# A change to a kernel

A Trainium2 kernel in Tile for eight cores. Each change is traced through the code before it is run; then its result is given, and at the end why.

## The reference

~~~python
import numpy as np
import jax
import jax.numpy as jnp
def _softmax(x, axis=-1):
    return jax.nn.softmax(x, axis=axis)
def _gelu(x):
    return jax.nn.gelu(x, approximate=True)
def _silu(x):
    return jax.nn.silu(x)
def _sigmoid(x):
    return jax.nn.sigmoid(x)
def _layernorm(x, axis=-1, eps=1e-05):
    m = jnp.mean(x, axis=axis, keepdims=True)
    v = jnp.var(x, axis=axis, keepdims=True)
    return (x - m) / jnp.sqrt(v + eps)
def _scatter_add(tgt, idx, src, axis=0):
    return tgt.at[idx].add(src)
def _segment_sum(src, seg, n):
    return jax.ops.segment_sum(src, seg, n)
kernel_name = 'mk_seq_postln_d1_jaxref_r8_d2a7df'
def setup_float32(seed: int=0):
    np.random.seed(seed)
    _w = jnp.asarray
    def _L0_attn_setup():
        import jax, jax.numpy as jnp
        import numpy as np
        B, N, DIM = (2, 256, 128)
        H = 16
        HD = DIM // H
        key = jax.random.key(0)
        ks = jax.random.split(key, 4)
        x = jax.random.normal(ks[0], (B, N, DIM), dtype=jnp.float32)
        w_qkv = jax.random.normal(ks[1], (DIM, 3 * DIM), dtype=jnp.float32) / np.sqrt(DIM)
        w_proj = jax.random.normal(ks[2], (DIM, DIM), dtype=jnp.float32) / np.sqrt(DIM)
        b_proj = jax.random.normal(ks[3], (DIM,), dtype=jnp.float32) * 0.01
        return {'x': x, 'w_qkv': w_qkv, 'w_proj': w_proj, 'b_proj': b_proj}
    _L0_attn_in = _L0_attn_setup()
    def _L0_ffn_setup():
        import jax, jax.numpy as jnp
        import numpy as np
        D_MODEL = 128
        H_SHARED = 256
        H_ROUTED = 128
        N_EXPERTS = 8
        TOP_K = 2
        key = jax.random.key(0)
        ks = jax.random.split(key, 8)
        B, T = (2, 256)
        sc_d = 1.0 / np.sqrt(D_MODEL)
        sc_hs = 1.0 / np.sqrt(H_SHARED)
        sc_hr = 1.0 / np.sqrt(H_ROUTED)
        return {'x': jax.random.normal(ks[0], (B, T, D_MODEL), dtype=jnp.float32), 'router_w': jax.random.normal(ks[1], (N_EXPERTS, D_MODEL), dtype=jnp.float32) * sc_d, 'router_bias': jnp.zeros((N_EXPERTS,), dtype=jnp.float32), 'sw1': jax.random.normal(ks[2], (D_MODEL, H_SHARED), dtype=jnp.float32) * sc_d, 'sw3': jax.random.normal(ks[3], (D_MODEL, H_SHARED), dtype=jnp.float32) * sc_d, 'sw2': jax.random.normal(ks[4], (H_SHARED, D_MODEL), dtype=jnp.float32) * sc_hs, 'ew1': jax.random.normal(ks[5], (N_EXPERTS, D_MODEL, H_ROUTED), dtype=jnp.float32) * sc_d, 'ew2': jax.random.normal(ks[6], (N_EXPERTS, H_ROUTED, D_MODEL), dtype=jnp.float32) * sc_hr}
    _L0_ffn_in = _L0_ffn_setup()
    _d = {'L0_attn_x': _L0_attn_in['x'], 'L0_attn_w_qkv': _L0_attn_in['w_qkv'], 'L0_attn_w_proj': _L0_attn_in['w_proj'], 'L0_attn_b_proj': _L0_attn_in['b_proj'], 'L0_ffn_router_w': _L0_ffn_in['router_w'], 'L0_ffn_router_bias': _L0_ffn_in['router_bias'], 'L0_ffn_sw1': _L0_ffn_in['sw1'], 'L0_ffn_sw3': _L0_ffn_in['sw3'], 'L0_ffn_sw2': _L0_ffn_in['sw2'], 'L0_ffn_ew1': _L0_ffn_in['ew1'], 'L0_ffn_ew2': _L0_ffn_in['ew2']}
    _x0 = _d['L0_attn_x']
    _d['L0_attn_x'] = jax.random.normal(jax.random.fold_in(jax.random.key(0), 1), (8, 1024, 128), dtype=_x0.dtype)
    del _x0
    return _d
def reference_float32(L0_attn_x, L0_attn_w_qkv, L0_attn_w_proj, L0_attn_b_proj, L0_ffn_router_w, L0_ffn_router_bias, L0_ffn_sw1, L0_ffn_sw3, L0_ffn_sw2, L0_ffn_ew1, L0_ffn_ew2):
    def _L0_attn_ref(x, w_qkv, w_proj, b_proj):
        import jax, jax.numpy as jnp
        import numpy as np
        B, N, DIM = (2, 256, 128)
        H = 16
        HD = DIM // H
        b, n, c = x.shape
        scale = HD ** (-0.5)
        qkv = jnp.einsum('bnc,cd->bnd', x, w_qkv)
        qkv = qkv.reshape(b, n, 3, H, HD).transpose(2, 0, 3, 1, 4)
        q, k, v = (qkv[0], qkv[1], qkv[2])
        q = q * scale
        attn = jnp.einsum('bhnd,bhmd->bhnm', q, k)
        attn = jax.nn.softmax(attn, axis=-1)
        out = jnp.einsum('bhnm,bhmd->bhnd', attn, v)
        out = out.transpose(0, 2, 1, 3).reshape(b, n, c)
        return jnp.einsum('bnc,cd->bnd', out, w_proj) + b_proj
    def _L0_ffn_ref(x, router_w, router_bias, sw1, sw3, sw2, ew1, ew2):
        import jax, jax.numpy as jnp
        import numpy as np
        D_MODEL = 128
        H_SHARED = 256
        H_ROUTED = 128
        N_EXPERTS = 8
        TOP_K = 2
        B, T, C = x.shape
        xf = x.reshape(-1, C)
        shared_out = jax.nn.silu(xf @ sw1) * (xf @ sw3) @ sw2
        s = jax.nn.sigmoid((xf @ router_w.T).astype(jnp.float32))
        sel_scores = s + router_bias.astype(jnp.float32)
        _, topk_idx = jax.lax.top_k(sel_scores, TOP_K)
        s_sel = jnp.take_along_axis(s, topk_idx, axis=1)
        denom = s_sel.sum(axis=1, keepdims=True)
        gates = jnp.where(denom > 1e-09, s_sel / (denom + 1e-09), 1.0 / TOP_K).astype(x.dtype)
        one_hot = jax.nn.one_hot(topk_idx, N_EXPERTS, dtype=x.dtype)
        comb = jnp.einsum('nke,nk->ne', one_hot, gates)
        h = jax.nn.gelu(jnp.einsum('nd,edh->neh', xf, ew1), approximate=False)
        y = jnp.einsum('neh,ehd->ned', h, ew2)
        routed_out = jnp.einsum('ned,ne->nd', y, comb)
        return (shared_out + routed_out).reshape(B, T, C)
    x = L0_attn_x
    x = _layernorm(x + _L0_attn_ref(x, L0_attn_w_qkv, L0_attn_w_proj, L0_attn_b_proj), axis=-1)
    x = _layernorm(x + _L0_ffn_ref(x, L0_ffn_router_w, L0_ffn_router_bias, L0_ffn_sw1, L0_ffn_sw3, L0_ffn_sw2, L0_ffn_ew1, L0_ffn_ew2), axis=-1)
    return x
_drawn_inputs = setup_float32
def setup_float32(seed=0):
    import zlib
    import numpy as np
    out = dict(_drawn_inputs(seed))
    spreads = {'L0_ffn_router_bias': (0.0, 0.1)}
    factors = {}
    for name, (base, spread) in spreads.items():
        noise = np.random.default_rng([zlib.crc32(name.encode()), seed]).standard_normal(out[name].shape)
        drawn = base * np.exp(spread * noise) if base else spread * noise
        out[name] = jnp.asarray(drawn.astype(out[name].dtype))
    for name, factor in factors.items():
        out[name] = (out[name] * factor).astype(out[name].dtype)
    return out
def setup_inputs():
    return {k: jnp.asarray(v).astype(jnp.bfloat16) for k, v in setup_float32(0).items()}
def reference(**inputs):
    out = reference_float32(**{k: v.astype(jnp.float32) for k, v in inputs.items()})
    return jax.tree.map(lambda v: v.astype(jnp.bfloat16), out)
~~~

## The kernel

This version passes the check below. Lines that stand in the diff are not repeated here, as marked.

~~~python
import concourse.tile as tile
from concourse import bass, mybir
from concourse.masks import make_identity
from concourse.kernels.custom_comms.mesh import tile_mesh_allgather_device
BF = mybir.dt.bfloat16
F32 = mybir.dt.float32
I32 = mybir.dt.int32
I16 = mybir.dt.int16
ACTF = mybir.ActivationFunctionType
OP = mybir.AluOpType
ET = mybir.EngineType
# ... lines 12 to 18 stand in the diff
QS = (HD ** -0.5) * LOG2E * 128.0
# ... lines 20 to 25 stand in the diff
def kernel(tc, ins, outs):
    nc = tc.nc
    out = outs[0]
# ... lines 29 to 43 stand in the diff
        nc.scalar.dma_start(out=W[:], in_=ins["L0_attn_w_qkv"][:, :])
        nc.sync.dma_start(out=X[:, 4:8, :], in_=xr[:, 4:8, :])
        rw8 = cp.tile([8, 128], BF, name="rw8")
# ... lines 47 to 65 stand in the diff
        identf = cp.tile([128, 128], F32, name="identf")
        make_identity(nc, identf[:])
# ... lines 68 to 76 stand in the diff
        nc.gpsimd.memset(VB[:], PB)
        xT = cp.tile([128, 8, 128], BF, name="xT")
        xTf = xT[:].rearrange("c t p -> c (t p)")
        QT = cp.tile([128, 4, NT], BF, name="QT")
        Qd = cp.tile([128, NT], BF, name="Qd")
        KT = cp.tile([128, NT], BF, name="KT")
        hsel = cp.tile([128, 4], F32, name="hsel")
        nc.vector.tensor_reduce(
            out=hsel[:], in_=identf[:].rearrange("p (g j d) -> p j g d", g=4, j=4), axis=mybir.AxisListType.XY, op=OP.add)
        qsel = cp.tile([128, 1], F32, name="qsel")
        nc.vector.tensor_scalar(out=qsel[:], in0=hsel[:, 0:1], scalar1=QS, scalar2=None, op0=OP.mult)
        def xpose(hf, pool, tag):
            xps = pool.tile([128, 4, 128], BF, name="xps", tag=tag)
            for t in range(4):
                nc.tensor.transpose(xps[:, t, :], X[:, hf * 4 + t, :], ident[:])
            return xps
        def proj_qk(p, qk, half):
            nc.tensor.matmul(p, lhsT=W[:, qk * 128:qk * 128 + 128], rhs=xTf[:, half * 512:half * 512 + 512], start=True, stop=True)
        def misc_k1():
            p = psd.tile([128, 512], F32, name="k1", tag="d")
            proj_qk(p[:], 1, 1)
            nc.vector.tensor_copy(out=KT[:, 512:1024], in_=p[:])
        def mask_q(half, j0):
            c = slice(half * 512, half * 512 + 512)
            for j in range(j0, 4):
                nc.gpsimd.tensor_scalar(out=QT[:, j, c], in0=Qd[:, c], scalar1=hsel[:, j:j + 1], scalar2=1.0, op0=OP.mult, op1=OP.mult)
        def misc_q1():
            p = psd.tile([128, 512], F32, name="q1", tag="d")
# ... lines 105 to 114 stand in the diff
            nc.gpsimd.tensor_scalar(out=VB[:, k, :, 0:8], in0=Va[:, k, :, 0:8], scalar1=PB, scalar2=1.0, op0=OP.mult, op1=OP.mult)
        def misc_rw():
            rwp = psd.tile([128, 8], BF, name="rwp", tag="d")
            nc.tensor.transpose(rwp[:], rw8[:], ident[0:8, 0:8])
# ... lines 119 to 125 stand in the diff
            for t in range(n):
                nc.vector.bn_stats(out=st[:, t, :], in_=y[:, t, :])
            for t in range(n):
                nc.vector.bn_aggr(out=mv[:, t, :], in_=st[:, t, :])
# ... lines 130 to 140 stand in the diff
        def newbank(shape, dt, name):
# ... lines 142 to 193 stand in the diff
            nc.vector.tensor_tensor(out=sel[:], in0=s[:], in1=rbf[:].unsqueeze(1).to_broadcast([128, T, E]), op=OP.add)
# ... lines 195 to 274 stand in the diff
                nc.vector.tensor_copy(out=cts[:], in_=ctp[:])
                cbd = dr.tile([T * E, 128], BF, name="cbd" + sx)
# ... lines 277 to 305 stand in the diff
            b, j, kg, g = slot
            t0, T = BLOCKS[b]
            r, w = 4 // T, T * 128
            R = slice(32 * g, 32 * g + 32)
            for kk in range(r):
                kt = kg * r + kk
                nc.tensor.matmul(
                    dst[:, kk * w:kk * w + w], lhsT=KT[R, kt * 128:kt * 128 + 128],
                    rhs=QT[R, j, t0 * 128:t0 * 128 + w], start=True, stop=True)
        def dve_exp(td):
            ib = dp.tile([128, 512], I16, name="ib")
            nc.vector.tensor_scalar(out=ib[:], in0=td[:], scalar1=16256.0, scalar2=0.0, op0=OP.add, op1=OP.max)
            mb = dp.tile([128, 512], I16, name="mb")
            nc.vector.tensor_scalar(out=mb[:], in0=ib[:], scalar1=0x7F, scalar2=0x3F80, op0=OP.bitwise_and, op1=OP.bitwise_or)
            eb = dp.tile([128, 512], I16, name="eb")
            nc.vector.tensor_scalar(out=eb[:], in0=ib[:], scalar1=0x7F80, scalar2=None, op0=OP.bitwise_and)
            em = dp.tile([128, 512], BF, name="em")
            nc.vector.tensor_tensor(out=em[:], in0=ib[:].bitcast(BF), in1=mb[:].bitcast(BF), op=OP.mult)
            return [(VA, em), (VB, eb[:].bitcast(BF))]
        avt = {}
        cnt = {}
        need = {}
        def avs(items):
            for (b, j, kg, g), rhs_list in items:
                t0, T = BLOCKS[b]
                r, w = 4 // T, T * 128
                if (b, j) not in avt:
                    avt[(b, j)] = pav.tile([128, 512], F32, name="avt", tag="av")
                A = avt[(b, j)]
                for n, (V, P) in enumerate(rhs_list):
                    for kk in range(r):
                        c = cnt.get((b, j, g), 0)
                        cnt[(b, j, g)] = c + 1
                        first, final = c == 0, c == need[(b, j, g)] - 1
                        cw = w if first or final else 256
                        for c0 in range(0, w, cw):
                            nc.tensor.matmul(
                                A[32 * g:32 * g + 32, c0:c0 + cw], lhsT=V[:, kg * r + kk, 4 * g + j, :],
                                rhs=P[:, kk * w + c0:kk * w + c0 + cw],
                                start=first, stop=final, tile_position=(0, 32 * g))
        def finish_group(b, j):
            t0, T = BLOCKS[b]
            w = T * 128
            A = avt.pop((b, j))
            As = wp.tile([128, 512], BF, name="As")
            nc.vector.tensor_copy(out=As[:, 0:w], in_=A[:, 0:w])
            return As
        def finish_group2(b, j, As):
            t0, T = BLOCKS[b]
            tp = pav.tile([128, T, 4, 32], BF, name="tp", tag="av")
            for t in range(T):
                nc.tensor.transpose(tp[:, t, :, :].rearrange("p g d -> p (g d)"), As[:, t * 128:t * 128 + 128], ident[:])
            rec = wp.tile([128, T, 4, 1], F32, name="rec" + str(T))
            nc.vector.reciprocal(out=rec[:], in_=tp[:, :, :, 8:9])
            nc.vector.tensor_tensor(
                out=O[:, t0:t0 + T, :, :].rearrange("p t (g j) d -> p t j g d", j=4)[:, :, j], in0=tp[:, :, :, 0:8],
                in1=rec[:].to_broadcast([128, T, 4, 8]), op=OP.mult)
# ... lines 363 to 379 stand in the diff
                t = psa.tile([128, 3, 512], F32, name="sc", tag="s")
                for u, slot in enumerate(slots):
                    score(t[:, u, :], slot)
# ... lines 383 to 468 stand in the diff
                    same = [it for it in avq if it[1][0:2] == key]
                    avq = [it for it in avq if it[1][0:2] != key]
                    avs([(it[1], it[2]) for it in same])
# ... lines 472 to 492 stand in the diff
~~~

## The check

Each version is built for the chip and then run in the instruction-level simulator with its race detector on. The run must end, and the outputs must be finite and agree with the reference within bounds. A version can fail by a data race, a semaphore race, a deadlock, NaN or inf, wrong values, a read of memory that it has not written, or a refusal by the build. The simulator fills memory that was never written with NaN and refuses most reads of bytes that still belong to an earlier tile. Tile gives a tile its slot at its first write; tiles of one tag take their slots in the order in which the code first writes them, while other ready work may be reordered; a deadlock over slots is found when the kernel is built.

## Change 1, to the kernel above

~~~diff
--- before.py
+++ after.py
@@ -12,7 +12,7 @@
 NT = 1024
 H = 16
 HD = 8
-D = 128
+D_ = 128
 E = 8
 LOG2E = 1.4426950408889634
 LN2 = 0.6931471805599453
@@ -20,6 +20,8 @@
 ESC = LN2 / 128.0
 PA = 0.33203125
 PB = 0.66796875
+STEP = 1.335
+INF = 1.0e9
 BLOCKS = [(0, 4), (4, 2), (6, 2)]
 def input_shard_spec():
     return {"L0_attn_x": (("core_a", "core_b", "hbm"), None, None)}
@@ -29,15 +31,15 @@
     x = ins["L0_attn_x"]
     with (
         tc.sbuf_pool(name="const", bufs=1) as cp,
-        tc.sbuf_pool(name="pp", bufs=7) as pp,
-        tc.sbuf_pool(name="dp", bufs=4) as dp,
+        tc.sbuf_pool(name="pp", bufs=8) as pp,
+        tc.sbuf_pool(name="dp", bufs=6) as dp,
         tc.sbuf_pool(name="work", bufs=2) as wp,
         tc.psum_pool(name="psd", bufs=1) as psd,
         tc.psum_pool(name="pav", bufs=1) as pav,
         tc.tile_pool(name="dr", bufs=2, space=bass.MemoryType.DRAM) as dr,
-        tc.manual_schedule(engines={ET.PE, ET.Activation}),
+        tc.manual_schedule(engines={ET.PE, ET.Activation, ET.DVE}),
     ):
-        X = cp.tile([128, 8, D], BF, name="X")
+        X = cp.tile([128, 8, D_], BF, name="X")
         xr = x[0].rearrange("(p t) c -> p t c", t=8)
         W = cp.tile([128, 384], BF, name="W")
         nc.sync.dma_start(out=X[:, 0:4, :], in_=xr[:, 0:4, :])
@@ -47,19 +49,19 @@
         nc.sync.dma_start(out=rw8[:], in_=ins["L0_ffn_router_w"][:, :])
         rbias = cp.tile([128, 8], BF, name="rbias")
         nc.sync.dma_start(out=rbias[:], in_=ins["L0_ffn_router_bias"][:].unsqueeze(0).to_broadcast([128, 8]))
-        bproj = cp.tile([1, D], BF, name="bproj")
+        bproj = cp.tile([1, D_], BF, name="bproj")
         nc.sync.dma_start(out=bproj[:], in_=ins["L0_attn_b_proj"][:].unsqueeze(0))
-        Wp = cp.tile([128, D], BF, name="Wp")
+        Wp = cp.tile([128, D_], BF, name="Wp")
         nc.sync.dma_start(out=Wp[:], in_=ins["L0_attn_w_proj"][:, :])
         sw1 = cp.tile([128, 256], BF, name="sw1")
         nc.sync.dma_start(out=sw1[:], in_=ins["L0_ffn_sw1"][:, :])
         sw3 = cp.tile([128, 256], BF, name="sw3")
         nc.sync.dma_start(out=sw3[:], in_=ins["L0_ffn_sw3"][:, :])
-        sw2 = cp.tile([128, 2, D], BF, name="sw2")
+        sw2 = cp.tile([128, 2, D_], BF, name="sw2")
         nc.sync.dma_start(out=sw2[:], in_=ins["L0_ffn_sw2"].rearrange("(k p) d -> p k d", p=128))
         ew1 = cp.tile([128, E, 128], BF, name="ew1")
         nc.sync.dma_start(out=ew1[:], in_=ins["L0_ffn_ew1"].rearrange("e d h -> d e h"))
-        ew2 = cp.tile([128, E, D], BF, name="ew2")
+        ew2 = cp.tile([128, E, D_], BF, name="ew2")
         nc.sync.dma_start(out=ew2[:], in_=ins["L0_ffn_ew2"].rearrange("e h d -> h e d"))
         ident = cp.tile([128, 128], BF, name="ident")
         make_identity(nc, ident[:])
@@ -68,9 +70,9 @@
         ones1 = cp.tile([1, 128], BF, name="ones1")
         nc.vector.memset(ones1[:], 1.0)
         mhalf = cp.tile([128, 4], F32, name="mhalf")
-        nc.gpsimd.memset(mhalf[:], -0.5)
+        nc.vector.memset(mhalf[:], -0.5)
         Va = cp.tile([128, 8, H, 32], BF, name="Va")
-        nc.gpsimd.memset(Va[:], 1.0)
+        nc.vector.memset(Va[:], 1.0)
         VA = cp.tile([128, 8, H, 32], BF, name="VA")
         VB = cp.tile([128, 8, H, 32], BF, name="VB")
         nc.gpsimd.memset(VA[:], PA)
@@ -105,10 +107,12 @@
             proj_qk(p[:], 0, 1)
             nc.vector.tensor_scalar(out=Qd[:, 512:1024], in0=p[:], scalar1=QS, scalar2=None, op0=OP.mult)
             mask_q(1, 0)
-        def misc_v(hf):
+        def misc_v1():
             vps = psd.tile([128, 4, 128], F32, name="vps", tag="d")
             for t in range(4):
-                nc.tensor.matmul(vps[:, t, :], lhsT=xT[:, hf * 4 + t, :], rhs=W[:, 256:384], start=True, stop=True)
+                nc.tensor.matmul(vps[:, t, :], lhsT=xT[:, 4 + t, :], rhs=W[:, 256:384], start=True, stop=True)
+            evac_v(1, vps)
+        def evac_v(hf, vps):
             k = slice(hf * 4, hf * 4 + 4)
             nc.vector.tensor_copy(out=Va[:, k, :, 0:8], in_=vps[:].rearrange("p t (h d) -> p t h d", h=H))
             nc.gpsimd.tensor_scalar(out=VA[:, k, :, 0:8], in0=Va[:, k, :, 0:8], scalar1=PA, scalar2=1.0, op0=OP.mult, op1=OP.mult)
@@ -119,7 +123,7 @@
             nc.vector.tensor_copy(out=rwT[:], in_=rwp[:])
             nc.vector.tensor_copy(out=rbf[:], in_=rbias[:])
         O = cp.tile([128, 8, H, HD], BF, name="O")
-        def layernorm(dst, y, n):
+        def ln_stats(y, n):
             st = wp.tile([128, n, 6], F32, name="ln_st")
             mv = wp.tile([128, n, 2], F32, name="ln_mv")
             rs = wp.tile([128, n], F32, name="ln_rs")
@@ -130,11 +134,21 @@
             ve = wp.tile([128, n], F32, name="ln_ve")
             nc.gpsimd.tensor_scalar(out=ve[:], in0=mv[:, :, 1], scalar1=1.0, scalar2=1e-5, op0=OP.mult, op1=OP.add)
             nc.gpsimd.tensor_tensor(out=rs[:], in0=ve[:], in1=mhalf[:, 0:n], op=OP.pow)
+            return mv, rs
+        def ln_apply(dst, y, n, mr):
+            mv, rs = mr
             for t in range(n):
                 nc.vector.tensor_scalar(
                     out=dst[:, t, :], in0=y[:, t, :], scalar1=mv[:, t, 0:1], scalar2=rs[:, t:t + 1],
                     op0=OP.subtract, op1=OP.mult,
                 )
+        clock = [0]
+        dve_t = [0.0]
+        def D(c, after=0.0):
+            dve_t[0] = max(dve_t[0], after, clock[0] * STEP + 0.3) + c
+            return dve_t[0]
+        def PEnow():
+            return (clock[0] + 1) * STEP + 0.6
         banks = [(psd, "d")]
         rot = [0]
         gp = []
@@ -142,52 +156,66 @@
             rot[0] += 1
             pool, tag = banks[rot[0] % len(banks)]
             return pool.tile(shape, dt, name=name, tag=tag)
-        def ffn(t0, T, mode):
+        inject = []
+        def ffn(t0, T, tail):
             N = T * 128
-            ds = lambda i: bass.ts(i, 128)
-            sx = str(T)
-            sb = f"_{t0}"
-            def bank(shape, dt, name):
-                return newbank(shape, dt, name)
+            ts = lambda i: bass.ts(i, 128)
+            sx, sb = str(T), f"_{t0}"
+            bank = newbank
             atp = bank([128, T, 128], BF, "atp")
             for t in range(T):
                 nc.tensor.transpose(atp[:, t, :], O[:, t0 + t, :, :].rearrange("p h d -> p (h d)"), ident[:])
             aT = wp.tile([128, T, 128], BF, name="aT" + sx)
             nc.vector.tensor_copy(out=aT[:], in_=atp[:])
-            yield 1, 2, 0.2 * T
-            yp = bank([128, T, D], F32, "yp")
+            e = D(0.06 + 0.07 * T, PEnow())
+            yield e, e + 0.2, True
+            yp = bank([128, T, D_], F32, "yp")
             for t in range(T):
                 nc.tensor.matmul(yp[:, t, :], lhsT=ident[:], rhs=X[:, t0 + t, :], start=True, stop=False)
                 nc.tensor.matmul(yp[:, t, :], lhsT=ones1[:], rhs=bproj[:], start=False, stop=False)
                 nc.tensor.matmul(yp[:, t, :], lhsT=aT[:, t, :], rhs=Wp[:], start=False, stop=True)
-            y1 = wp.tile([128, T, D], F32, name="y1" + sx, bufs=1)
-            layernorm(y1, yp, T)
-            yield 4, 4, 0.5 * T + 0.3
+            y1 = wp.tile([128, T, D_], F32, name="y1" + sx, bufs=1)
+            mr = ln_stats(yp, T)
+            e = D(0.28 * T, PEnow() + 0.2 * T)
+            yield INF, e + 0.55 + 0.17 * T, False
+            ln_apply(y1, yp, T, mr)
+            e = D(0.32 * T)
+            yield e, e + 0.1, True
             ytp = bank([128, T, 128], F32, "ytp")
             for t in range(T):
                 nc.tensor.transpose(ytp[:, t, :], y1[:, t, :], identf[:])
             yT = wp.tile([128, N], BF, name="yT" + sb, bufs=1)
-            yTf = wp.tile([128, T, 128], F32, name="yTf" + sx, bufs=1)
             yL = wp.tile([128, T, 128], BF, name="yL" + sx, bufs=1)
-            if mode == "tail":
+            yT3 = yT[:].rearrange("d (t p) -> d t p", t=T)
+            if tail:
                 nc.scalar.copy(yT[:], ytp[:].rearrange("d t p -> d (t p)"))
-                nc.vector.tensor_tensor(out=yL[:], in0=ytp[:], in1=yT[:].rearrange("d (t p) -> d t p", t=T), op=OP.subtract)
-                yield 0, 0, 0
+                nc.vector.tensor_tensor(out=yL[:], in0=ytp[:], in1=yT3, op=OP.subtract)
+                yield
             else:
+                yTf = wp.tile([128, T, 128], F32, name="yTf" + sx, bufs=1)
                 nc.vector.tensor_copy(out=yTf[:], in_=ytp[:])
                 nc.gpsimd.tensor_copy(out=yT[:], in_=yTf[:].rearrange("d t p -> d (t p)"))
-                nc.gpsimd.tensor_tensor(out=yL[:], in0=yTf[:], in1=yT[:].rearrange("d (t p) -> d t p", t=T), op=OP.subtract)
-                yield 1, 4, 0.2 * T
+                nc.gpsimd.tensor_tensor(out=yL[:], in0=yTf[:], in1=yT3, op=OP.subtract)
+                e = D(0.06 + 0.14 * T, PEnow())
+                yield e, e + 0.3 + 0.55 * T, True
             rp = bank([128, T, E], F32, "rp")
             for t in range(T):
-                nc.tensor.matmul(rp[:, t, :], lhsT=yT[:, t * 128:t * 128 + 128], rhs=rwT[:], start=True, stop=False)
+                nc.tensor.matmul(rp[:, t, :], lhsT=yT[:, ts(t)], rhs=rwT[:], start=True, stop=False)
                 nc.tensor.matmul(rp[:, t, :], lhsT=yL[:, t, :], rhs=rwT[:], start=False, stop=True)
-            if mode == "tail":
-                yield 0, 0, 0
+            if tail:
+                aps = [bank([128, N], F32, "ap_") for _ in range(2)]
+                for k in range(2):
+                    nc.tensor.matmul(aps[k][:], lhsT=sw1[:, ts(k)], rhs=yT[:], start=True, stop=True)
             else:
-                yield 2, 1, 0
+                yield INF, PEnow() - 0.7, False
             th = wp.tile([128, T, E], F32, name="th" + sx)
             nc.scalar.activation(out=th[:], in_=rp[:], func=ACTF.Tanh, scale=0.5)
+            if tail:
+                tas = []
+                for k in range(2):
+                    ta = wp.tile([128, N], F32, name="tat" + sx)
+                    nc.scalar.activation(out=ta[:], in_=aps[k][:], func=ACTF.Tanh, scale=0.5)
+                    tas.append(ta)
             s = wp.tile([128, T, E], F32, name="s" + sx)
             nc.vector.tensor_scalar(out=s[:], in0=th[:], scalar1=0.5, scalar2=0.5, op0=OP.mult, op1=OP.add)
             sel = wp.tile([128, T, E], F32, name="sel" + sx)
@@ -195,80 +223,84 @@
             top = wp.tile([128, T, 8], F32, name="top" + sx)
             for t in range(T):
                 nc.vector.max(out=top[:, t, :], in_=sel[:, t, :])
+            SH = wp.tile([128, 2, N], BF, name="SH" + sb, bufs=1)
+            us = []
+            def sh1(k, ap_, ta):
+                u = wp.tile([128, N], F32, name="u" + sx)
+                nc.vector.scalar_tensor_tensor(out=u[:], in0=ta[:], scalar=1.0, in1=ap_[:], op0=OP.add, op1=OP.mult)
+                us.append(u)
+            def sh2(k):
+                bp = bank([128, N], F32, "bp")
+                nc.tensor.matmul(bp[:], lhsT=sw3[:, ts(k)], rhs=yT[:], start=True, stop=True)
+                nc.vector.scalar_tensor_tensor(out=SH[:, k, :], in0=us[k][:], scalar=0.5, in1=bp[:], op0=OP.mult, op1=OP.mult)
+            if tail:
+                sh1(0, aps[0], tas[0])
             nc.vector.memset(top[:, :, 2:8], -3.0e38)
             rep = wp.tile([128, T, E], F32, name="rep" + sx)
             for t in range(T):
                 nc.vector.match_replace(out=rep[:, t, :], in_to_replace=top[:, t, :], in_values=sel[:, t, :], imm_value=-3.3e38)
+            if tail:
+                sh1(1, aps[1], tas[1])
             mask = wp.tile([128, T, E], F32, name="mask" + sx)
             nc.vector.tensor_tensor(out=mask[:], in0=rep[:], in1=sel[:], op=OP.not_equal)
             gs = wp.tile([128, T, E], F32, name="gs" + sx)
             nc.vector.tensor_tensor(out=gs[:], in0=mask[:], in1=s[:], op=OP.mult)
             den = wp.tile([128, T], F32, name="den" + sx)
             nc.vector.tensor_reduce(out=den[:], in_=gs[:], axis=mybir.AxisListType.X, op=OP.add)
-            ok = wp.tile([128, T], F32, name="ok" + sx)
-            nc.vector.tensor_scalar(out=ok[:], in0=den[:], scalar1=1e-9, scalar2=None, op0=OP.is_gt)
+            if tail:
+                sh2(0)
             de = wp.tile([128, T], F32, name="de" + sx)
             nc.vector.tensor_scalar(out=de[:], in0=den[:], scalar1=1e-9, scalar2=None, op0=OP.add)
+            hh = wp.tile([128, T], F32, name="hh" + sx)
+            nc.vector.tensor_scalar(out=hh[:], in0=den[:], scalar1=1e-9, scalar2=0.5, op0=OP.is_le, op1=OP.mult)
             rc = wp.tile([128, T], F32, name="rc" + sx)
             nc.vector.reciprocal(out=rc[:], in_=de[:])
-            nc.vector.tensor_tensor(out=rc[:], in0=rc[:], in1=ok[:], op=OP.mult)
-            hh = wp.tile([128, T], F32, name="hh" + sx)
-            nc.vector.tensor_scalar(out=hh[:], in0=ok[:], scalar1=-0.5, scalar2=0.5, op0=OP.mult, op1=OP.add)
+            if tail:
+                sh2(1)
+            rg = wp.tile([128, T], F32, name="rg" + sx)
+            nc.vector.scalar_tensor_tensor(out=rg[:], in0=den[:], scalar=1e-9, in1=rc[:], op0=OP.is_gt, op1=OP.mult)
             c1 = wp.tile([128, T, E], F32, name="c1" + sx)
-            nc.vector.tensor_tensor(out=c1[:], in0=gs[:], in1=rc[:].unsqueeze(2).to_broadcast([128, T, E]), op=OP.mult)
-            c2 = wp.tile([128, T, E], F32, name="c2" + sx)
-            nc.vector.tensor_tensor(out=c2[:], in0=mask[:], in1=hh[:].unsqueeze(2).to_broadcast([128, T, E]), op=OP.mult)
+            for t in range(T):
+                nc.vector.tensor_scalar(out=c1[:, t, :], in0=s[:, t, :], scalar1=rg[:, t:t + 1], scalar2=hh[:, t:t + 1], op0=OP.mult, op1=OP.add)
             comb = wp.tile([128, T, E], BF, name="comb" + sb)
-            nc.vector.tensor_tensor(out=comb[:], in0=c1[:], in1=c2[:], op=OP.add)
-            yield 1, 2, 2.5
-            SH = wp.tile([128, 2, N], BF, name="SH" + sb, bufs=1)
-            def sh0(k):
-                ap_ = bank([128, N], F32, "ap_")
-                nc.tensor.matmul(ap_[:], lhsT=sw1[:, k * 128:k * 128 + 128], rhs=yT[:], start=True, stop=True)
-                return ap_
-            def sh1(ap_):
-                ta = wp.tile([128, N], F32, name="ta" + sx, bufs=1)
-                nc.scalar.activation(out=ta[:], in_=ap_[:], func=ACTF.Tanh, scale=0.5)
-                u = wp.tile([128, N], F32, name="u" + sx)
-                nc.vector.scalar_tensor_tensor(out=u[:], in0=ta[:], scalar=1.0, in1=ap_[:], op0=OP.add, op1=OP.mult)
-                return u
-            def sh2(k, u):
-                bp = bank([128, N], F32, "bp")
-                nc.tensor.matmul(bp[:], lhsT=sw3[:, k * 128:k * 128 + 128], rhs=yT[:], start=True, stop=True)
-                nc.vector.scalar_tensor_tensor(out=SH[:, k, :], in0=u[:], scalar=0.5, in1=bp[:], op0=OP.mult, op1=OP.mult)
+            nc.vector.tensor_tensor(out=comb[:], in0=c1[:], in1=mask[:], op=OP.mult)
             G = wp.tile([128, E, N], BF, name="G" + sb, bufs=1)
             GC = wp.tile([128, E, N], BF, name="GC" + sb, bufs=1)
-            per = 1024 // N
-            def gelu(e0):
-                hp = gp[0].tile([128, per, N], F32, name="hp" + sx, tag="s")
-                for i in range(per):
+            def gelu_mm(e0, n, pool):
+                hp = pool.tile([128, n, N], F32, name="hp" + sx, tag="s")
+                for i in range(n):
                     nc.tensor.matmul(hp[:, i, :], lhsT=ew1[:, e0 + i, :], rhs=yT[:], start=True, stop=True)
-                nc.scalar.activation(out=G[:, e0:e0 + per, :], in_=hp[:], func=ACTF.Gelu)
-            if mode == "tail":
+                return hp
+            def gelu_act(e0, n, hp):
+                nc.scalar.activation(out=G[:, e0:e0 + n, :], in_=hp[:], func=ACTF.Gelu)
+            if tail:
+                per = 1024 // N
                 for e0 in range(0, E, per):
-                    gelu(e0)
-                us = [sh1(sh0(k)) for k in range(2)]
-                for k in range(2):
-                    sh2(k, us[k])
-                yield 0, 0, 0
+                    gelu_act(e0, per, gelu_mm(e0, per, gp[0]))
+                yield
                 pe = 4 // T
-                for e in range(0, E, pe):
+                for e0 in range(0, E, pe):
                     cb = bank([128, pe, T, 128], F32, "cb")
                     for q in range(pe):
                         for t in range(T):
-                            nc.tensor.matmul(cb[:, q, t, :], lhsT=comb[:, t, e + q:e + q + 1].to_broadcast([128, 128]), rhs=ident[:], start=True, stop=True)
+                            nc.tensor.matmul(cb[:, q, t, :], lhsT=comb[:, t, e0 + q:e0 + q + 1].to_broadcast([128, 128]), rhs=ident[:], start=True, stop=True)
                     nc.vector.tensor_tensor(
-                        out=GC[:, e:e + pe, :], in0=G[:, e:e + pe, :], in1=cb[:].rearrange("m q t p -> m q (t p)"), op=OP.mult)
+                        out=GC[:, e0:e0 + pe, :], in0=G[:, e0:e0 + pe, :], in1=cb[:].rearrange("m q t p -> m q (t p)"), op=OP.mult)
             else:
-                us = []
+                e = D(2.6 + 0.25 * T, PEnow() - 0.4)
+                yield clock[0] * STEP + 1.0, PEnow(), True
                 for k in range(2):
-                    ap_ = sh0(k)
-                    yield 3, 1, 0
-                    us.append(sh1(ap_))
-                    yield 2, 2, 0.15 * T
-                for k in range(2):
-                    sh2(k, us[k])
-                    yield 1, 2, 0.15 * T
+                    ap_ = bank([128, N], F32, "ap_")
+                    nc.tensor.matmul(ap_[:], lhsT=sw1[:, ts(k)], rhs=yT[:], start=True, stop=True)
+                    yield INF, PEnow() - 0.7, False
+                    ta = wp.tile([128, N], F32, name="ta" + sx, bufs=1)
+                    nc.scalar.activation(out=ta[:], in_=ap_[:], func=ACTF.Tanh, scale=0.5)
+                    sh1(k, ap_, ta)
+                    e = D(0.06 + 0.14 * T, PEnow() - 0.3)
+                    yield e, e + 0.1, True
+                    sh2(k)
+                    e = D(0.06 + 0.14 * T, PEnow())
+                    yield e, e, True
                 ctp = bank([T * E, 128], BF, "ctp")
                 nc.tensor.transpose(ctp[:], comb[:].rearrange("p t e -> p (t e)"), ident[:])
                 cts = wp.tile([T * E, 128], BF, name="cts" + sx)
@@ -277,29 +309,45 @@
                 nc.sync.dma_start(out=cbd[:], in_=cts[:])
                 cbs = wp.tile([128, T, E, 128], BF, name="cbs" + sb, bufs=1)
                 nc.sync.dma_start(out=cbs[:].rearrange("q t e p -> q (t e) p"), in_=cbd[:].unsqueeze(0).to_broadcast([128, T * E, 128]))
-                yield "late"
-                for e0 in range(0, E, per):
-                    gelu(e0)
-                    for e in range(e0, e0 + per):
-                        eng = nc.gpsimd if e % 2 else nc.vector
-                        eng.tensor_tensor(out=GC[:, e, :].rearrange("h (t p) -> h t p", t=T), in0=G[:, e, :].rearrange("h (t p) -> h t p", t=T), in1=cbs[:, :, e, :], op=OP.mult)
-                    yield "gelu"
-            op_ = bank([128, T, D], F32, "op_")
-            for t in range(T):
-                nc.tensor.matmul(op_[:, t, :], lhsT=yT[:, ds(t)], rhs=ident[:], start=True, stop=False)
+                e = D(0.14, PEnow())
+                yield e, e, False
+                done = []
+                per = 1536 // N
+                groups = [(e0, min(per, E - e0)) for e0 in range(0, E, per)]
+                yield "gelu"
+                for e0, n in groups:
+                    inject.append((lambda e0=e0, n=n: gelu_mm(e0, n, psa_pool[0]), lambda hp, e0=e0, n=n: (gelu_act(e0, n, hp), done.append(clock[0] * STEP))))
+                while len(done) < len(groups):
+                    yield 0.0, 0.0, False
+                for e0 in range(E):
+                    eng = nc.gpsimd if e0 % 2 else nc.vector
+                    eng.tensor_tensor(out=GC[:, e0, :].rearrange("h (t p) -> h t p", t=T), in0=G[:, e0, :].rearrange("h (t p) -> h t p", t=T), in1=cbs[:, :, e0, :], op=OP.mult)
+                e = max(D(4 * (0.07 + 0.067 * T), done[-1] + 1.4), done[-1] + 1.6 + 1.1 * T)
+                yield 0.0, e, True
+            op_ = bank([128, T, D_], F32, "op_")
+            for t in range(T):
+                nc.tensor.matmul(op_[:, t, :], lhsT=yT[:, ts(t)], rhs=ident[:], start=True, stop=False)
                 for k in range(2):
-                    nc.tensor.matmul(op_[:, t, :], lhsT=SH[:, k, ds(t)], rhs=sw2[:, k, :], start=False, stop=False)
-                for e in range(E):
-                    nc.tensor.matmul(op_[:, t, :], lhsT=GC[:, e, ds(t)], rhs=ew2[:, e, :], start=False, stop=(e == E - 1))
-            zo = wp.tile([128, T, D], BF, name="zo" + sb)
-            layernorm(zo, op_, T)
-            ev = wp.tile([128, 8, T * D], BF, name="ev" + sb, bufs=1)
+                    nc.tensor.matmul(op_[:, t, :], lhsT=SH[:, k, ts(t)], rhs=sw2[:, k, :], start=False, stop=False)
+                for e0 in range(E):
+                    nc.tensor.matmul(op_[:, t, :], lhsT=GC[:, e0, ts(t)], rhs=ew2[:, e0, :], start=False, stop=(e0 == E - 1))
+                if not tail and t < T - 1:
+                    yield INF, 0.0, False
+            zo = wp.tile([128, T, D_], BF, name="zo" + sb)
+            mr = ln_stats(op_, T)
+            if not tail:
+                e = D(0.28 * T, PEnow() + 0.6)
+                yield INF, e + 0.55 + 0.17 * T, False
+            ln_apply(zo, op_, T, mr)
+            e = D(0.32 * T)
+            ev = wp.tile([128, 8, T * D_], BF, name="ev" + sb, bufs=1)
             tile_mesh_allgather_device(
                 tc, ev[:], zo[:].rearrange("p t c -> p (t c)"), "R p f -> S p R f", replica_groups=[list(range(8))])
             nc.sync.dma_start(
                 out=out.rearrange("r (p t) c -> p r t c", t=8)[:, :, t0:t0 + T, :],
                 in_=ev[:].rearrange("p r (t c) -> p r t c", t=T))
-            yield 0
+            if not tail:
+                yield e, INF, False
         stream = [(b, j, kg, g) for b in range(len(BLOCKS)) for j in range(4) for kg in range(2 * BLOCKS[b][1]) for g in range(4)]
         left = list(stream)
         def score(dst, slot):
@@ -363,17 +411,19 @@
         rwT = cp.tile([128, 8], BF, name="rwT")
         rbf = cp.tile([128, 8], F32, name="rbf")
         gens = []
+        psa_pool = []
         with tc.psum_pool(name="psa", bufs=2) as psa:
+            psa_pool.append(psa)
             inflight = []
-            pos = [0]
-            debt = [0.0]
-            psd_free = [0]
+            psd_free = [0.0]
             for slot in stream:
                 q = (slot[0], slot[1], slot[3])
                 need[q] = need.get(q, 0) + 4 // BLOCKS[slot[0]][1]
-            def extra(slot):
-                need[(slot[0], slot[1], slot[3])] += 4 // BLOCKS[slot[0]][1]
             def prefetch(use_dve):
+                if inject:
+                    mm, act = inject.pop(0)
+                    inflight.append((None, act, mm()))
+                    return
                 if not left:
                     return
                 slots = [left.pop(0) for _ in range(min(3, len(left)))]
@@ -383,86 +433,99 @@
                 dv = []
                 if use_dve and len(left) > 6:
                     slot = left.pop(0)
-                    extra(slot)
+                    need[(slot[0], slot[1], slot[3])] += 4 // BLOCKS[slot[0]][1]
                     td = psd.tile([128, 512], F32, name="sd", tag="d")
                     score(td[:], slot)
                     dv.append((slot, dve_exp(td)))
-                    debt[0] += 1.35
+                    e = D(0.6, PEnow() - 0.1)
+                    psd_free[0] = e
+                    dv.append(D(0.8))
                 inflight.append((slots, t, dv))
-            x0 = xpose(0, psd, "d")
-            nc.vector.tensor_copy(out=xT[:, 0:2, :], in_=x0[:, 0:2, :])
-            nc.scalar.copy(xT[:, 2:4, :], x0[:, 2:4, :])
-            lead = psa.tile([128, 3, 512], F32, name="lead", tag="s")
-            proj_qk(lead[:, 0, :], 0, 0)
-            proj_qk(lead[:, 1, :], 1, 0)
-            nc.vector.tensor_scalar(out=QT[:, 0, 0:512], in0=lead[:, 0, :], scalar1=qsel[:], scalar2=None, op0=OP.mult)
-            nc.scalar.copy(KT[:, 0:512], lead[:, 1, :])
-            nc.vector.tensor_scalar(out=Qd[:, 0:512], in0=lead[:, 0, :], scalar1=QS, scalar2=None, op0=OP.mult)
+            xa = psd.tile([128, 2, 128], BF, name="xa", tag="d")
+            xb = pav.tile([128, 2, 128], BF, name="xb", tag="av")
+            for t in range(2):
+                nc.tensor.transpose(xa[:, t, :], X[:, t, :], ident[:])
+            for t in range(2):
+                nc.tensor.transpose(xb[:, t, :], X[:, 2 + t, :], ident[:])
+            nc.vector.tensor_copy(out=xT[:, 0:2, :], in_=xa[:])
+            nc.scalar.copy(xT[:, 2:4, :], xb[:])
+            lq = psa.tile([128, 512], F32, name="lq", tag="s")
+            lk = psa.tile([128, 512], F32, name="lk", tag="s")
+            proj_qk(lq[:], 0, 0)
+            proj_qk(lk[:], 1, 0)
+            nc.vector.tensor_scalar(out=QT[:, 0, 0:512], in0=lq[:], scalar1=qsel[:], scalar2=None, op0=OP.mult)
+            nc.scalar.copy(KT[:, 0:512], lk[:])
+            x1 = xpose(1, pav, "av")
+            v0 = psd.tile([128, 4, 128], F32, name="v0", tag="d")
+            for t in range(4):
+                nc.tensor.matmul(v0[:, t, :], lhsT=xT[:, t, :], rhs=W[:, 256:384], start=True, stop=True)
+            nc.vector.tensor_scalar(out=Qd[:, 0:512], in0=lq[:], scalar1=QS, scalar2=None, op0=OP.mult)
+            prefetch(False)
+            evac_v(0, v0)
+            nc.vector.tensor_copy(out=xT[:, 4:8, :], in_=x1[:])
             mask_q(0, 1)
             prefetch(False)
-            x1 = xpose(1, pav, "av")
-            nc.vector.tensor_copy(out=xT[:, 4:8, :], in_=x1[:])
-            misc_v(0)
-            prefetch(False)
-            pend = [misc_k1, lambda: misc_v(1), misc_rw, misc_q1]
+            dve_t[0] = 0.8
+            pend = [misc_k1, misc_v1, misc_q1, misc_rw]
             avq = []
             fin = []
-            hold = 0
+            hold = 0.0
             i = -1
             while inflight:
                 i += 1
+                clock[0] = i
                 slots, sc, dv = inflight.pop(0)
-                n = len(slots)
-                P = pp.tile([128, 3, 512], BF, name="P")
-                nc.scalar.activation(out=P[:, 0:n, :], in_=sc[:, 0:n, :], func=ACTF.Exp, scale=ESC)
-                for u, slot in enumerate(slots):
-                    avq.append((i + 1, slot, [(Va, P[:, u, :])]))
-                for slot, rhs in dv:
-                    avq.append((i + 2, slot, rhs))
-                debt[0] = max(0.0, debt[0] - 1.33)
-                misc = None
-                if pend:
-                    misc = pend[0]
+                if slots is None:
+                    sc(dv)
                 else:
+                    n = len(slots)
+                    P = pp.tile([128, 3, 512], BF, name="P")
+                    nc.scalar.activation(out=P[:, 0:n, :], in_=sc[:, 0:n, :], func=ACTF.Exp, scale=ESC)
+                    for u, slot in enumerate(slots):
+                        avq.append((0.0, slot, [(Va, P[:, u, :])]))
+                    if dv:
+                        avq.append((dv[1], dv[0][0], dv[0][1]))
+                pe_t = (i + 1) * STEP
+                def run(bank_turn):
                     for gn in gens:
-                        if gn[0] != "late" and gn[0] <= i:
-                            misc = gn
-                            break
-                prefetch(misc is None and debt[0] < 1.0 and psd_free[0] <= i)
-                while fin and (fin[0][0] <= i or not inflight):
+                        if gn[1] <= (pe_t if bank_turn else i * STEP + 0.2) and gn[2] == bank_turn and (not bank_turn or psd_free[0] <= pe_t):
+                            r = next(gn[0])
+                            if r == "gelu":
+                                gn[1], gn[2] = (0.0, False) if gelu_ok(gn) else (INF, "gelu")
+                                continue
+                            if r[0] > 0.0:
+                                psd_free[0] = r[0]
+                            gn[1], gn[2] = r[1], r[2]
+                def gelu_ok(gn):
+                    if gn is gens[-1] and len(gens) == 2:
+                        gens[0][1], gens[0][2] = 0.0, False
+                        return True
+                    return False
+                run(False)
+                want = not any(gn[2] is True and gn[1] <= pe_t + STEP for gn in gens) and not pend
+                prefetch(want and dve_t[0] <= pe_t + 0.5 and psd_free[0] <= pe_t + 0.1)
+                while fin and (fin[0][0] <= pe_t or not inflight):
                     _, b, j, As = fin.pop(0)
                     finish_group2(b, j, As)
-                    hold = i + 2
-                    debt[0] += 0.4
+                    hold = D(0.35, PEnow() - 0.1)
                     if j == 3 and b < 2:
-                        gens.append([i + 3, ffn(BLOCKS[b][0], BLOCKS[b][1], "late")])
-                if i >= hold and not fin and avq:
+                        gens.append([ffn(BLOCKS[b][0], BLOCKS[b][1], False), hold + 0.1, True])
+                if pe_t >= hold and not fin and avq:
                     key = avq[0][1][0:2]
                     same = [it for it in avq if it[1][0:2] == key]
-                    closing = any(it[1][0:2] != key for it in avq) or not inflight
-                    ready = [it for it in same if it[0] <= i or not inflight]
+                    ready = [it for it in same if it[0] <= pe_t or not inflight]
                     if inflight:
-                        ready = ready[:8]
+                        ready = ready[:7]
                     avq = [it for it in avq if not any(it is x for x in ready)]
                     avs([(it[1], it[2]) for it in ready])
-                    if len(ready) == len(same) and closing:
-                        b, j = key
-                        assert all(cnt[(b, j, g)] == need[(b, j, g)] for g in range(4))
-                        fin.append((i + 1, b, j, finish_group(b, j)))
-                        debt[0] += 0.7
-                if misc is not None and (psd_free[0] <= i or not pend):
-                    if pend:
-                        pend.pop(0)()
-                        psd_free[0] = i + 1
-                        debt[0] += 0.7
-                    else:
-                        r = next(misc[1])
-                        if r == "late":
-                            misc[0] = r
-                        else:
-                            psd_free[0] = i + r[0]
-                            misc[0] = i + r[1]
-                            debt[0] += r[2]
+                    if len(ready) == len(same) and all(cnt.get(key + (g,)) == need[key + (g,)] for g in range(4)):
+                        As = finish_group(*key)
+                        e = D(0.06 + 0.14 * BLOCKS[key[0]][1], PEnow() + 0.5)
+                        fin.append((e, key[0], key[1], As))
+                if pend and psd_free[0] <= pe_t:
+                    pend.pop(0)()
+                    psd_free[0] = D(0.65, PEnow())
+                run(True)
             while avq or fin:
                 if avq:
                     key = avq[0][1][0:2]
@@ -472,21 +535,13 @@
                     fin.append((0, key[0], key[1], finish_group(*key)))
                 _, b, j, As = fin.pop(0)
                 finish_group2(b, j, As)
-                if j == 3 and b < 2:
-                    gens.append([0, ffn(BLOCKS[b][0], BLOCKS[b][1], "late")])
-            for gn in gens:
-                while gn[0] != "late":
-                    gn[0] = next(gn[1])
         with (
             tc.psum_pool(name="pg", bufs=2) as pg,
             tc.psum_pool(name="pt", bufs=2) as pt,
         ):
             gp.append(pg)
             banks[:] = [(psd, "d"), (pav, "av"), (pt, "t"), (pt, "t")]
-            bf = ffn(BLOCKS[2][0], BLOCKS[2][1], "tail")
-            la, lb = [gn[1] for gn in gens]
-            for gen in (la, la, bf, la, bf, la, lb, bf, bf, lb, bf, la, bf, lb):
-                next(gen, None)
-            for gen in (la, lb, bf):
-                for _ in gen:
-                    pass
+            bf = ffn(BLOCKS[2][0], BLOCKS[2][1], True)
+            for gen in [bf] + [gn[0] for gn in gens]:
+                for r in gen:
+                    assert r != "gelu"
~~~

### Trace

1. Hunks in order.
 - `D` becomes `D_`; `STEP` and `INF` are added.
 - `pp` goes 7→8 and `dp` 4→6; DVE joins `manual_schedule`.
 - The `mhalf` and `Va` memsets move to DVE; `misc_v` splits into `misc_v1`/`evac_v`.
 - `layernorm` splits into `ln_stats`/`ln_apply`; a build-time clock (`D()`, `PEnow`) is added.
 - `ffn` yields (psd hold, resume time, bank turn); gate algebra changes; gelu goes through `inject` into tag "s".
 - The prologue uses `xa`, `xb`, `lq`, `lk`, `v0`. The main loop is re-timed.
 - The final driver runs `bf`, then the older generators, under `assert r != "gelu"`.

2. Names. Is a bare `D` still used as 128? Every old use (`X`, `bproj`, `Wp`, `sw2`, `ew2`, `yp`, `y1`, `op_`, `zo`, `ev`) is renamed in the diff, and later `D(` is always the function. `psa_pool` and `gelu_ok` are bound before their first call.

3. Space. `pp` adds 3 KiB and `dp` adds 8 KiB. Rough totals: const 50, `pp` 24, `dp` 24, `wp` about 100, near 198 KiB of about 208. PSUM in the loop is 1+1+2×3 = 8 banks; in the tail, `pg` 2×2, `pt` 2, `psd` 1, `pav` 1, again 8. `hp` of 3×512 or 6×256 fp32 is 3 banks and no matmul crosses one.

4. Prologue. `xa` is read by DVE before `v0` takes "d"; `xb` is read by ACT before `x1` takes "av". `lq`'s last read, the `Qd` line, precedes the `prefetch` that reuses its slot. First scores need `QT[:,0,0:512]` and `KT[:,0:512]`, both written. `misc_k1` runs at the end of i=0 with only slots 0..8 scored (kt ≤ 2); `misc_v1` at i=1, `misc_q1` at 2, `misc_rw` at 3. Keys kt ≥ 4 begin at slot 16, so nothing is read unwritten.

5. Gates. Old: gs·rc·ok + mask·hh. New: mask·(s·rg + hh), with rg = (den>1e-9)·rc and hh = 0.5·(den≤1e-9). These are equal. Both per-partition scalars are fp32, as the Trainium skill's VectorE page demands. Each DVE operation takes at most one PSUM tensor, as its PSUM page requires: `yL` reads `ytp` against SBUF, `sh1` reads `ap_` against `ta`.

6. Does "d" (one buffer) ever get a second tile while the first awaits a later read? That would deadlock PE against DVE. Steps leaving a tile open (`yp`, `rp`, `ap_`, `op_`) yield INF, so `psd_free` blocks the DVE prefetch, `pend` and bank turns. Bank-turn False resumptions only read or extend the open tile. Steps yielding a finite value have already issued their readers.

7. Could the P backlog exceed 8? `finish_group` at i=18 gives e = pe_t+2.52, so `finish_group2` comes at i=20 and `avs` resumes at i=22. By then 14 items wait, and 7 leave per trip. The worst, at i=32, has 17 items, oldest popped at 28 and drained by 36. About five P tiles are alive. `dp` holds about three live exps of six.

8. Does the second generator reach "gelu" while the loop lives? After it, injection needs one more `run(False)` followed by a `prefetch`. Simulating: DVE prefetches fall on even i from 4 to 38, so slots prefetched are 22 at i=4, 127 at i=34, 130 at i=35, 141 at i=38. Group (0,3) finishes at 37, `finish_group2` at 39, and generator 0 is appended. It runs `atp` 40, `yp` 41, `ln_apply` 45, `ytp` 46, `rp` 49, gates 50, `ap_` 51, `sh1` 52, `sh2` 54, `ap_` 56, `sh1` 57, `sh2` 58, `ctp` 59, "gelu" 61 (parked as INF). One more DVE slot is taken at 47, so 169 slots are out there.

9. Block 1 finishes at 42, 47, 52, 57; generator 1 is appended at 59. It runs `atp` 60, `yp` 61, `ln_apply` and `ytp` 64, `rp` 66, gates 67, `ap_` 68, `sh1` 69, `sh2` 71, `ap_` 72, `sh1` 73, `sh2` 74, `ctp` 75. The `ctp` yield is pe_t+0.99. At 76 it stands at -0.345, above the -1.135 threshold; at 77 it is -1.68, so "gelu" returns at 77.

10. Slots from i=48 on come three a trip: 172 at 48, 208 at 60, 256 at 76. At 77 the pop takes the set prefetched at 75 and 76's remains. `gelu_ok` holds (last of two generators), setting both to (0.0, False). At 78 the last set is popped, `run(False)` injects 3+2 groups, and the following `prefetch` takes one, so `inflight` is not empty. The margin is one iteration, but the schedule is build-time arithmetic and does not vary between runs.

11. Does the loop end with an `op_` half accumulated in psd? `bf` runs first afterwards and could wait for that bank for ever. Injected groups act at 79..83. Generator 0 has its three at 81 and yields resume time done+1.6+4.4, i.e. pe_t(81)+4.67, beyond pe_t(83). Generator 1 finishes at 83 and resumes near pe_t(83)+2.46. The loop ends at 83 with neither `op_` begun and psd free. Both are past "gelu" and past their `done` wait, so the assert and the `while len(done)` loop are met safely.

12. Accumulation. `need` grows at prefetch, before that slot's `avs`, and already includes every stream slot, so `final` cannot come early. `avq` keeps group order, and `not fin` stops a new `avt` while `tp` is due.

13. Tail. Banks rotate over four slots; `rp`, `aps[0]`, `aps[1]` and `bp` occupy consecutive ones, and the next `bp` reuses `rp`'s, already read by `th`. Two `tat2` and two `u2` buffers match their two live tiles. `sh1(0)` and `sh1(1)` precede both `sh2` calls. Each generator runs to its end in turn, so no slot cycle forms.

14. DVE in program order: does it ever wait on something emitted later? `ln_apply` needs Pool's `rs`, emitted in `ln_stats`; products need `cbs`, whose DMAs were emitted before; `sh1` follows its tanh. All inputs come earlier. The `Va` memset precedes `evac_v`, and Tile orders DVE against Pool.

15. Weighing: no failure was met. The riskiest new access is the injected gelu into tag "s" at the end of the stream, closed by `run(False)` standing before `prefetch` at i=78. Its one-trip margin, with the hand arithmetic behind it, is the remaining doubt; a slip there would be a build that never ends. Forecast: it passes.

Verdict before the run: it passes the check (chance of passing: 85 in 100).

### Result

The version passed the check.

## Why change 1 passed

A near version produced NaN or inf:

~~~text
concourse.bass_interp.WorkerFailure: Worker process crashed during simulation: 1 (exit code 1), 2 (exit code 1), 3 (exit code 1), 4 (exit code 1), 5 (exit code 1), 6 (exit code 1), 7 (exit code 1), 8 (exit code 1)
Worker 1 raised bass_rust.NonfiniteError: atp_977 has 32768 nan elements, 50%
(The other workers' errors are in this exception's `raised`, and on stderr.)
~~~

From that version to this one:

~~~diff
--- before.py
+++ after.py
@@ -514,5 +514,4 @@
                     key = avq[0][1][0:2]
                     same = [it for it in avq if it[1][0:2] == key]
-                    closing = any(it[1][0:2] != key for it in avq) or not left
                     ready = [it for it in same if it[0] <= pe_t or not inflight]
                     if inflight:
@@ -520,5 +519,5 @@
                     avq = [it for it in avq if not any(it is x for x in ready)]
                     avs([(it[1], it[2]) for it in ready])
-                    if len(ready) == len(same) and closing and all(cnt[key + (g,)] == need[key + (g,)] for g in range(4)):
+                    if len(ready) == len(same) and all(cnt.get(key + (g,)) == need[key + (g,)] for g in range(4)):
                         As = finish_group(*key)
                         e = D(0.06 + 0.14 * BLOCKS[key[0]][1], PEnow() + 0.5)
~~~

The easiest place to break was closing an attention group. `finish_group` is reached only while the group's key stands at `avq[0]`. A group whose last items drain without passing the test is never revisited, and its part of `O` stays unwritten.

Earlier, `avq.append((i + 1, slot, ...` kept items back one trip, so the next set was already queued at a boundary. The change appends `0.0`, so a group can drain alone. The near version still asked for `closing`: another key queued, or `not left`.

Prefetched slots total 32 at i=7 and 64 at i=16, exactly the ends of (0,0) and (0,1). Their sets are popped at 9 and 18 with no other key queued and `left` not empty, so both groups are skipped. Key (0,2) ends at slot 95, popped at 28 beside 96 to 98, and closes.

Two of four `j` missing is half of `O` for block 0. The message agrees: 32768 is 50% of a 128×4×128 `atp`.

Here `cnt.get(key + (g,)) == need[key + (g,)]` closes a group by its own counts. `need` includes every stream slot and grows when a DVE slot is prefetched, so it cannot match early. `.get` covers a `g` not yet counted. The rule comes from the code; that never-written memory is filled with NaN is the checker's.

On a chip. No chip run of this version is shown, and a pass in the simulator leaves that open.

The trace in hindsight. The forecast was right. Step 12 came nearest: "`need` grows at prefetch, before that slot's `avs`" is why the count test cannot fire early. It did not ask whether a group could drain without being closed, nor notice that the one-trip delay of `avq` items had gone, so the risk that the near version shows was left unexamined. Step 7's close at i=18 is (0,1) and recounts: 1.9 + 0.62 = 2.52; 14 items at 22 and 17 at 32 also recount. Step 8's 22, 127, 130, 141 and 169 and step 11's 4.67 and 2.46 recount. Step 5 puts one rule too strongly: the Trainium skill's VectorE page asks that two per-partition scalars of one instruction share a dtype, not that they be fp32; the code meets it either way. The space total in step 3 is a rough estimate. The pass settles the space doubt and step 15's doubt about a build that never ends.

To carry over. When a change to a build-time schedule lets queued work be consumed in the trip that queues it, check that a group's closing test depends on its own counts and not on later work already queued, by running the batch boundaries by hand.
